# A change to a kernel

A Trainium2 kernel in raw Bass. Each change is traced through the code before it is run; then its result is given, and at the end why.

## The inputs

From the reference program:

~~~python
kernel_name = 'mk_xattn_ffn_d2_seqx_r4_0936c1'
~~~

The reference program's inputs, by name, type and shape:

~~~text
x: float32 [4, 512, 512]
ctx_2048: float32 [4, 1601, 512]
mask_BxS2_ik0: int32 [4, 1601]
L0_xattn_wq: float32 [512, 512]
L0_xattn_bq: float32 [512]
L0_xattn_wkv: float32 [1024, 512]
L0_xattn_bkv: float32 [1024]
L0_xattn_wp: float32 [512, 512]
L0_xattn_bp: float32 [512]
L0_ffn_W1: float32 [2048, 512]
L0_ffn_W2: float32 [512, 2048]
L1_xattn_Wq: float32 [512, 512]
L1_xattn_bq: float32 [512]
L1_xattn_Wk: float32 [512, 512]
L1_xattn_bk: float32 [512]
L1_xattn_Wv: float32 [512, 512]
L1_xattn_bv: float32 [512]
L1_xattn_Wo: float32 [512, 512]
L1_xattn_bo: float32 [512]
L1_xattn_ln_gamma: float32 [512]
L1_xattn_ln_beta: float32 [512]
L1_xattn_residual_scale: float32 []
L1_ffn_W_up: float32 [512, 512]
L1_ffn_W_down: float32 [512, 512]
L1_ffn_W_gate: float32 [8, 512]
L1_ffn_W_expert: float32 [512, 512]
~~~

## The kernel

This version passes the check below. Parts that the changes do not touch are left out, as marked.

~~~python
from contextlib import ExitStack
from itertools import chain
import concourse.bass as bass
from concourse import mybir
F32 = mybir.dt.float32
F32R = mybir.dt.float32r
BF16 = mybir.dt.bfloat16
I32 = mybir.dt.int32
ALU = mybir.AluOpType
ACT = mybir.ActivationFunctionType
AX = mybir.AxisListType
P = 128
B, S, D, T, H, FF, NE = 4, 512, 512, 1601, 16, 2048, 8
DH = D // H
KT = D // P
# ... lines 16 to 19 left out
TT = -(-T // P)
TP = T + T % 2
TROWS = [min(P, T - P * i) for i in range(TT)]
# ... lines 23 to 28 left out
class Banks:
    def __init__(self, slots):
        self.slots, self.at, self.where = slots, -1, {}
        self.free, self.taken, self.turn = {s: None for s in slots}, {s: 0 for s in slots}, 0
    def take(self, key, among=None):
# ... lines 34 to 36 left out
        self.where[key] = self.at
# ... lines 38 to 40 left out
class Chain:
    def __init__(self, sem):
        self.sem, self.n = sem, 0
    def after(self, instruction):
        instruction.then_inc(self.sem, 1)
        self.n += 1
# ... lines 47 to 52 stand in the diff
    return dram[b].rearrange("(r p) d -> p r d", p=P)
class Norm:
    def __init__(self, sbuf, sem, tag):
        self.stats = sbuf(f"stats_{tag}", [P, RT, 6])
        self.mv = sbuf(f"mv_{tag}", [P, RT, 2])
        self.ve = sbuf(f"ve_{tag}", [P, RT])
        self.r = sbuf(f"r_{tag}", [P, RT])
        self.t = sbuf(f"t_{tag}", [P, RT])
        self.var_ready, self.root_ready = sem(f"var_ready_{tag}"), sem(f"root_ready_{tag}")
def build(nc, a, out):
    with ExitStack() as stack:
        V, A, M, G, Y = nc.vector, nc.scalar, nc.tensor, nc.gpsimd, nc.sync
        psum = stack.enter_context(nc.psum_tensor("psum", [P, 8, 512], F32))
        bank = lambda i: psum[:, i, :]
        def allocator(scope):
            return lambda name, shape, dt=F32: scope.enter_context(nc.sbuf_tensor(name, shape, dt))
        def same_place(sbuf, first, second):
            with ExitStack() as brief:
                one = allocator(brief)(*first)
            two = sbuf(*second)
            return one, two
# ... lines 74 to 80 left out
        v_rows = [scratch(f"v_rows{n}", (B, TT * P, D)) for n in range(2)]
# ... lines 82 to 90 left out
        def opened(scope):
            mine = []
            def sem(name):
                mine.append(scope.enter_context(nc.semaphore(name)))
                return mine[-1]
# ... lines 96 to 101 left out
        def load(dst, src, sem):
            dst, src = (x.bitcast(F32) if x.dtype == F32R else x for x in (dst, src))
            Y.dma_start(dst, src).then_inc(sem, 16)
        store = load
        def products(dst, terms, start=True, stop=True):
            for n, (lhs, rhs) in enumerate(terms):
                m = M.matmul(dst, lhs, rhs, start=start and n == 0, stop=stop and n == len(terms) - 1)
            return m
        def transposes(dst, rows, k):
            for r in range(RT):
                m = M.transpose(dst[:, r * P:(r + 1) * P], rows[:, r, k * P:(k + 1) * P], ident[:])
            return m
        def row_products(dst, columns):
            for r in range(RT):
                m = M.matmul(dst[:, r * P:(r + 1) * P], columns[:, r:r + 1].to_broadcast([P, P]), ident[:],
                             start=True, stop=True)
            return m
        def norm_on_dve(own, nm, rows, normed, turn, done):
# ... lines 120 to 126 left out
            V.tensor_scalar(nm.ve[:], nm.mv[:, :, 1], EPS, None, ALU.add).then_inc(nm.var_ready, 1)
# ... lines 128 to 134 left out
            s = own.after(V.tensor_scalar(nm.t[:], nm.t[:], -0.5, 1.5, ALU.mult, ALU.add))
# ... lines 136 to 150 left out
        def quantise_on_dve(own, rows, scale, recip, done):
# ... lines 152 to 163 left out
            s = own.after(V.tensor_scalar(rows[:], rows[:], -127.0, MAGIC, ALU.max, ALU.add))
# ... lines 165 to 171 left out
        G.affine_select(out=ident[:], in_=ident[:], compare_op=ALU.not_equal, fill=1.0,
                        base=0, pattern=[[-1, P]], channel_multiplier=1)
# ... lines 174 to 181 stand in the diff
                n = dram.shape[0] // P
                hi = sbuf(f"{name}_hi", [P, n, padded or width], F32R)
                lo = sbuf(f"{name}_lo", [P, n, padded or width], F32R)
                for k in range(n):
                    for c in range(0, width, 512):
                        w = min(512, width - c)
                        self.tiles.append((dram[k * P:(k + 1) * P, c:c + w], hi[:, k, c:c + w], lo[:, k, c:c + w], w))
                return hi, lo
# ... lines 190 to 199 stand in the diff
                i = j % len(self.stage)
                A.wait_ge(self.landed[i], 16 * (j // len(self.stage)) + 16)
# ... lines 202 to 223 stand in the diff
                sem, close = opened(scope)
                TILES = 2 * (NG * len(KCH) + TT)
                WP = 3
                raw = [context[:, k, :] for k in range(KT)]
# ... lines 228 to 234 stand in the diff
                bq = sbuf("q0_bq", [P, KT])
                parts = [sbuf(f"q0_part{j}", [P, S], F32R) for j in range(2)]
# ... lines 237 to 239 left out
                kt_hi = [sbuf(f"kt_hi{i}", [P, TP], F32R) for i in range(2)]
                kt_lo = [sbuf(f"kt_lo{i}", [P, TP], F32R) for i in range(2)]
# ... lines 242 to 268 stand in the diff
                           *(d[NG * c:NG * (c + 1), :, k, :].rearrange("f p c -> p f c") for d in (w1_hi_d, w1_lo_d)))
                          for c in range(FF // D) for k in range(KT)]
                halved += [(a["w2_t"][f * P:(f + 1) * P, :], w2_hi_d[f], w2_lo_d[f]) for f in range(FT)]
                halved += [(a["wq1_t"][k * P:(k + 1) * P, :], wq_hi_d[k], wq_lo_d[k]) for k in range(KT)]
# ... lines 273 to 277 left out
                kv_banks, q_banks = Banks(range(6)), Banks((6, 7))
# ... lines 279 to 293 left out
                def v_index(b, n, t):
                    return (b * 2 + n) * TT + t
# ... lines 296 to 299 left out
                def k_terms(n, g, k, c0, cw):
                    w_hi, w_lo = wk[n]
# ... lines 302 to 307 left out
                def pe_program():
                    def weight_turns():
                        for _ in range(LATE - 1):
# ... lines 311 to 382 left out
                    for b in range(B):
# ... lines 384 to 386 left out
                        for c in range(len(KCH)):
                            slot, free = kv_banks.take(tile_index(b, 0, c), among=kv_slots(b))
                            if free:
                                M.wait_ge(*free)
                            kv_banks.freed_by(evicted, tile_index(b, 0, c) + 1)
# ... lines 392 to 398 stand in the diff
                                             start=k == 0, stop=k == KT - 1)
                                if k == KT - 1:
# ... lines 401 to 407 stand in the diff
                                        continue
                                    i = tile_index(b, n, g * len(KCH) + c)
                                    slot, free = kv_banks.take(i, among=kv_slots(b))
# ... lines 411 to 416 left out
                                    kv_banks.freed_by(evicted, i + 1)
                                    next(side, None)
# ... lines 419 to 425 stand in the diff
                                if free:
                                    M.wait_ge(*free)
                                terms = []
                                for k in range(KT):
                                    terms += three(c_hi[:, k, t * P:t * P + height], c_lo[:, k, t * P:t * P + height],
                                                   w_hi[:, k, :], w_lo[:, k, :])
                                products(bank(slot)[0:height, :], terms).then_inc(tile_done, 1)
                                kv_banks.freed_by(evicted, i + 1)
                                next(side, None)
                                next(more, None)
                        for _ in chain(side, more):
                            pass
                def act_program():
                    def weight_turns():
                        for _ in range(LATE - 1):
                            yield
                        for k in range(KT):
# ... lines 443 to 451 stand in the diff
                            yield
                            A.wait_ge(h_landed, 16 * (n + 1))
                            if n:
                                A.wait_ge(h_stored, 32 * n)
                            A.activation(h_hi[:], h_raw[:], ACT.Copy).then_inc(h_hi_done, 1)
                            for _ in range(JOB_TICKS - 2):
                                yield
# ... lines 459 to 466 left out
                    def q_of(b):
                        for _ in range(query_ticks(b) if b else 24 - 3):
# ... lines 469 to 475 stand in the diff
                            A.wait_ge(wp_stored, 32)
                        A.activation(step_row[:], bank(q_banks.where["step", b]), ACT.Copy).then_inc(stepped, 1)
# ... lines 478 to 480 left out
                        for k in range(KT):
                            A.wait_ge(turned_ps, KT * job(b) + k + 1)
                            A.activation(xq_t[:, k, :], bank(q_banks.where["turn", b, k]),
                                         ACT.Copy).then_inc(turned, 1)
                            yield
                    def projection_weight():
# ... lines 487 to 489 left out
                        for k in range(KT):
                            A.wait_ge(turned_ps, KT * WP + k + 1)
                            A.activation(xq_t[:, k, :], bank(q_banks.where["wp", k]), ACT.Copy).then_inc(turned, 1)
                            yield
# ... lines 494 to 500 stand in the diff
                        if b:
# ... lines 502 to 508 stand in the diff
                                A.activation(c_hi[:, k, c0:end], raw[k][:, c0:end], ACT.Copy).then_inc(ctx_hi_done, 1)
                        if b == 0:
                            A.wait_ge(biases, 16 * 5)
                        for n in range(2):
                            for g in range(NG):
# ... lines 514 to 516 left out
                                for c, (c0, cw) in enumerate(KCH):
                                    i = tile_index(b, n, g * len(KCH) + c)
                                    A.wait_ge(tile_done, i + 1)
                                    A.activation(kt_hi[s][:, c0:c0 + cw], bank(kv_banks.where[i])[:, 0:cw],
                                                 ACT.Identity, bias=bk[n][:, g:g + 1]).then_inc(k_hi_done, 1)
                                    if n or g:
                                        next(more, None)
                                        next(side, None)
                                        next(beside, None)
                            for t in range(TT):
                                next(side, None)
                                next(beside, None)
                        for _ in side:
                            pass
                    for _ in beside:
                        pass
                def dve_program():
                    def weight_turns():
                        V.wait_ge(rows_landed, 16)
# ... lines 536 to 544 stand in the diff
                            yield
                            V.wait_ge(h_hi_done, n + 1)
                            V.tensor_tensor(h_lo[:], h_raw[:], f32(h_hi[:]), ALU.subtract).then_inc(h_lo_done, 1)
                            for _ in range(JOB_TICKS - 2):
                                yield
                    def q_of(b):
# ... lines 551 to 561 left out
                        for g in range(NG):
# ... lines 563 to 566 left out
                            V.scalar_tensor_tensor(out=full[:], in0=bank(q_banks.where["q", b, g]),
                                                   scalar=w_step[:, g:g + 1], in1=step_row[:],
# ... lines 569 to 572 left out
                            s = own.after(V.tensor_scalar(parts[0][:], full[:], bq[:, g:g + 1], None, ALU.add))
                            V.wait_ge(own.sem, s)
                            V.scalar_tensor_tensor(out=parts[1][:], in0=full[:], scalar=bq[:, g:g + 1],
                                                   in1=f32(parts[0][:]), op0=ALU.add,
# ... lines 577 to 591 left out
                                yield
                    V.tensor_reduce(pick[96:128, :], ident[96:128, 96:104].rearrange("p (j two) -> p j two", two=2),
# ... lines 594 to 600 stand in the diff
                        if b:
# ... lines 602 to 608 stand in the diff
                                V.tensor_tensor(c_lo[:, k, c0:end], raw[k][:, c0:end], f32(c_hi[:, k, c0:end]),
                                                ALU.subtract).then_inc(ctx_lo_done, 1)
                        if b == 0:
                            V.wait_ge(biases, 16 * 5)
                        for n in range(2):
                            for g in range(NG):
# ... lines 615 to 617 left out
                                for c, (c0, cw) in enumerate(KCH):
                                    i = tile_index(b, n, g * len(KCH) + c)
                                    V.wait_ge(k_hi_done, k_index(b, n, g, c) + 1)
                                    V.scalar_tensor_tensor(
                                        out=kt_lo[s][:, c0:c0 + cw], in0=bank(kv_banks.where[i])[:, 0:cw],
                                        scalar=bk[n][:, g:g + 1], in1=f32(kt_hi[s][:, c0:c0 + cw]),
                                        op0=ALU.add, op1=ALU.subtract).then_inc(evicted, 1)
                                    if n or g:
                                        next(side, None)
# ... lines 627 to 640 stand in the diff
                                next(more, None)
                        for _ in chain(side, more):
                            pass
# ... lines 644 to 670 stand in the diff
                                yield
                        Y.wait_ge(turned_ps, KT * max(job(b), 1))
# ... lines 673 to 675 left out
                        for g in range(NG):
                            u = b * NG + g
                            Y.wait_ge(q_split, u + 1)
                            store(q_hi[0][u], parts[0][:], q_stored)
                            store(q_lo[0][u], parts[1][:], q_stored)
# ... lines 681 to 685 left out
                        if b == WP - 2:
# ... lines 687 to 689 left out
                            store(wp_t_d, xq_t[:], wp_stored)
                            Y.wait_ge(w_row_done, 1)
                            store(wp_row_d, step_row[:], wp_stored)
                    def load_keys(u, landed):
                        for quarter in range(3):
                            part = slice(quarter * DH, (quarter + 1) * DH)
                            load(next_k[u][part, :, :], (k_hi, k_lo, k_hi)[quarter][0][u].rearrange("(j d) t -> d j t", d=DH),
# ... lines 697 to 699 left out
                    def load_queries(u, landed):
                        for quarter in range(3):
                            part = slice(quarter * DH, (quarter + 1) * DH)
                            load(next_q[u][part, :, :], (q_hi, q_hi, q_lo)[quarter][0][u].rearrange("(j d) t -> d j t", d=DH),
                                 landed)
                    def next_units():
# ... lines 706 to 714 left out
                            yield
                        Y.wait_ge(tile_done, tile_index(B - 1, 1, 0))
# ... lines 717 to 732 stand in the diff
                        next(side, None)
                        for n in range(2):
                            for g in range(NG):
                                u, s = k_turn(b, n, g), k_turn(b, n, g) % 2
                                for _ in range(len(KCH) - 1):
                                    next(side, None)
                                    next(more, None)
                                    if n or g:
                                        next(beside, None)
                                Y.wait_ge(k_hi_done, k_index(b, n, g, 3) + 1)
                                store(k_hi[n][b * NG + g], kt_hi[s][:], k_stored[s])
                                Y.wait_ge(evicted, tile_index(b, n, g * len(KCH) + 3) + 1)
                                store(k_lo[n][b * NG + g], kt_lo[s][:], k_stored[s])
# ... lines 746 to 748 left out
                                next(side, None)
                                next(more, None)
                                if n or g:
                                    next(beside, None)
# ... lines 753 to 759 stand in the diff
                        for _ in chain(side, more):
                            pass
                    for _ in beside:
# ... lines 763 to 770 stand in the diff
                    Y.wait_ge(unit_1_landed, 16 * 6)
# ... lines 772 to 777 left out
        def attention_0(next_k, next_q, win_max):
            NQ, NSLOT, NPROBS, LAG, CLOSE_AT, TURN_AT, WINDOWS = 3, 3, 8, 2, 4, 11, 3
            LAST_SUM = 1
            with ExitStack() as scope:
# ... lines 782 to 785 left out
                v_st = [sbuf(f"v_st0{s}", [P, TT, P]) for s in range(2)]
# ... lines 787 to 807 left out
                def tile(u, t):
                    return u * TT + t
# ... lines 810 to 828 left out
                def steps():
                    for i in range(UNITS * TT + LAG):
                        u, t = divmod(i, TT)
                        vu, vt = divmod(i - LAG, TT)
                        yield (u, t) if u < UNITS else None, (vu, vt) if vu >= 0 else None
                def pe_program():
# ... lines 835 to 856 left out
                    def closing(u):
# ... lines 858 to 860 left out
                        for w, src in enumerate((acc_sb, den_sb)):
                            for r in range(RT):
                                m = M.transpose(window(slot)[:, w, r * P:(r + 1) * P], src[:, r * P:(r + 1) * P],
# ... lines 864 to 878 left out
                    def values(u, t):
# ... lines 880 to 885 left out
                        for j in range(HPG):
                            m = M.matmul(acc[j * DH:(j + 1) * DH, :], v_st[u % 2][0:rows, t, j * DH:(j + 1) * DH],
                                         pr[0:rows, j, :], start=(t == 0), stop=(t == TT - 1))
# ... lines 889 to 891 left out
                        if t == TT - 1:
# ... lines 893 to 935 left out
                def act_program():
                    def exps(u, t):
                        rows, i = TROWS[t], tile(u, t)
                        if i >= NPROBS:
                            A.wait_ge(tile_read, i - NPROBS + 1)
                            pu, pt = divmod(i - NPROBS, TT)
                            if pt < pooled_tiles(pu):
                                A.wait_ge(pool_added, pool_reads(pu, pt))
                        for j in range(HPG):
                            A.wait_ge(scored, score(u, t, j) + 1)
                            A.activation(probs[i % NPROBS][0:rows, j, :],
                                         bank(score_banks.where["score", u, t, j])[0:rows, :], ACT.Exp,
# ... lines 948 to 956 left out
                    for now, behind in steps():
                        if now:
                            exps(*now)
                        if behind and behind[1] == TT - 1:
# ... lines 961 to 964 left out
                def dve_program():
                    def max_of(u, i):
                        j, r, c = window_of(i)
                        V.wait_ge(max_ps, max_window(u, i) + 1)
                        V.tensor_reduce(win_max[:, r, j, c:c + 1], window(windows.where["max", u, i])[:, :, 0:MV],
                                        AX.XY, ALU.max).then_inc(max_done, 1)
                    def turn(u):
# ... lines 972 to 979 left out
                        V.tensor_reduce(max_cols[:, :, 97:104:2], max_pair[:], AX.X, ALU.add,
                                        negate=True).then_inc(columns, 1)
                    def spread(u):
                        V.wait_ge(turned_ps, u + 1)
                        for j in range(0, HPG, 2):
                            V.tensor_copy(q_st[u % NSLOT][96:128, j:j + 2, :],
                                          window(windows.where["turn", u])[96:128, 0:1, :].to_broadcast([DH, 2, S])
# ... lines 987 to 1016 left out
                def pool_program():
                    for u in range(UNITS):
                        for k in range(1, pooled_tiles(u)):
                            G.wait_ge(exp_done, score(u, k, HPG))
                            if k == 1:
                                if u >= 2:
                                    G.wait_ge(summed, u - 1)
                                before = probs[tile(u, 0) % NPROBS]
                            else:
                                G.wait_ge(pool_added, adds(u) + k - 1)
                                before = pooled[u % 2]
                            G.tensor_tensor(pooled[u % 2][:], before[:], probs[tile(u, k) % NPROBS][:],
                                            ALU.add).then_inc(pool_added, 1)
# ... lines 1030 to 1068 left out
        def ffn_0_and_q_projection_1(early_k, x_hi, x_lo, v_view, mask_i, bound):
            with ExitStack() as scope:
# ... lines 1071 to 1114 left out
                def pe_program():
# ... lines 1116 to 1201 left out
                    for b in range(B):
                        sides = [projected(b + 1) if b + 1 < B else iter(()), queries(b - 1) if b else iter(())]
# ... lines 1204 to 1219 left out
                def act_program():
                    def projected(b):
                        for _ in range(8):
                            yield
                        for k in range(KT):
# ... lines 1225 to 1227 left out
                            A.activation(oq_t[:, k, :], bank(hidden.where["q", b, k]), ACT.Copy).then_inc(q_turned, 1)
# ... lines 1229 to 1267 left out
                    for b in range(B):
                        sides = [projected(b + 1) if b + 1 < B else iter(()), queries(b - 1) if b else iter(())]
# ... lines 1270 to 1284 left out
                def dve_program():
                    def projected(b):
# ... lines 1287 to 1292 left out
                        for r in range(RT):
# ... lines 1294 to 1307 left out
                            V.tensor_tensor(now[:, r, :], now[:, r, :], y[r % 2][:], ALU.add).then_inc(y_done, 1)
# ... lines 1309 to 1358 left out
                    for b in range(B):
                        sides = [projected(b + 1) if b + 1 < B else iter(()), queries(b - 1) if b else iter(())]
# ... lines 1361 to 1373 left out
                        for r in range(RT):
                            V.wait_ge(summed, b * RT + r + 1)
                            V.tensor_tensor(rows[b % 2][:, r, :], bank(4 + r), rows[b % 2][:, r, :],
                                            ALU.add).then_inc(added, 1)
# ... lines 1378 to 1387 left out
                def sp_program():
# ... lines 1389 to 1436 left out
                    for quarter in range(4):
                        part = slice(quarter * DH, (quarter + 1) * DH)
# ... lines 1439 to 1462 left out
        def attention_1(early_k, early_q, early_v, bound):
            n, NQ = 1, 4
            POOLED = [0, 1, 3, 5, 7, 9, 11]
            FIRST_SUM, LAG, W, NPROBS, CLOSE = 2, 2, 2, 5, 8
            HALVES = HPG // W
            with ExitStack() as scope:
# ... lines 1469 to 1591 left out
                def act_program():
                    def exps(u, t, half):
                        rows, i = TROWS[t], tile(u, t)
                        dst = probs[i % NPROBS][0:rows, half * W:half * W + W, :]
                        A.wait_ge(clipped, score(u, t, half) + 1)
                        A.activation(dst, dst, ACT.Exp, scale=1.0 / ROOT).then_inc(exp_done, 1)
# ... lines 1598 to 1609 left out
                def dve_program():
                    def closing(u):
# ... lines 1612 to 1620 left out
                        V.scalar_tensor_tensor(out=rec[:], in0=unity[:], scalar=2.0 - 1e-8, in1=rec[:],
                                               op0=ALU.add, op1=ALU.mult).then_inc(inverted, 1)
# ... lines 1623 to 1653 left out
                def pool_program():
                    for u in range(UNITS):
                        for k in range(1, len(POOLED)):
# ... lines 1657 to 1659 left out
                            if k == 1:
                                if u:
                                    G.wait_ge(summed, u)
                                before = probs[tile(u, POOLED[0]) % NPROBS]
                            else:
                                G.wait_ge(pool_added, adds(u) + k - 1)
                                before = pooled
                            G.tensor_tensor(pooled[:], before[:], this[:], ALU.add).then_inc(pool_added, 1)
# ... lines 1668 to 1702 left out
        def out_projection_and_ffn_1():
            with ExitStack() as scope:
# ... lines 1705 to 1713 left out
                h_hi, h_lo = sbuf("f1_h_hi", [P, KT, S], F32R), sbuf("f1_h_lo", [P, KT, S], F32R)
# ... lines 1715 to 1718 left out
                weights = SplitWeights(sem, [residual[:, r, :] for r in range(RT)] +
# ... lines 1720 to 1742 left out
                def pe_program():
# ... lines 1744 to 1775 left out
                    weights.wait_on_pe(NWO)
# ... lines 1777 to 1779 left out
                    weights.wait_on_pe(NW)
                    for b in range(B):
# ... lines 1782 to 1811 left out
                        for r in range(RT):
# ... lines 1813 to 1815 left out
                            products(ps, of_rows(r, h_hi, h_lo, wd_hi, wd_lo)).then_inc(down_ps, 1)
# ... lines 1817 to 1822 left out
                def act_program():
# ... lines 1824 to 1849 left out
                    for b in range(B):
                        if b:
                            A.wait_ge(stored, 16 * b)
                        else:
                            weights.wait_staged(A)
# ... lines 1855 to 1861 left out
                        A.activation(logits_t[:], bank(banks.where["g", b]), ACT.Copy).then_inc(g_copied, 1)
# ... lines 1863 to 1865 left out
                        for f in range(KT):
                            A.wait_ge(up_ps, b * KT + f + 1)
                            A.activation(h_hi[:, f, :], bank(banks.where["up", b, f]), ACT.Relu).then_inc(h_hi_done, 1)
# ... lines 1869 to 1876 left out
                def dve_program():
                    def projected(b):
# ... lines 1879 to 1887 left out
                        for r in range(RT):
                            V.wait_ge(d_ps, b * RT + r + 1)
                            V.tensor_tensor(delta[:, r, :], bank(banks.where["d", b, r]), bo[:],
                                            ALU.add).then_inc(d_read, 1)
# ... lines 1892 to 1898 left out
                        for r in range(RT):
                            s = own.after(V.tensor_tensor(delta[:, r, :], delta[:, r, :], gamma[:], ALU.mult))
                            V.wait_ge(own.sem, s)
                            V.tensor_tensor(rows[:, r, :], rows[:, r, :], delta[:, r, :], ALU.add).then_inc(x_done, 1)
# ... lines 1903 to 1924 left out
                    for b in range(B):
# ... lines 1926 to 1961 left out
                        for r in range(RT):
                            V.wait_ge(ex_ps, b * RT + r + 1)
                            V.scalar_tensor_tensor(out=residual[:, r, :], in0=bank(banks.where["ex", b, r]),
                                                   scalar=weight[:, r:r + 1], in1=residual[:, r, :], op0=ALU.mult,
                                                   op1=ALU.add).then_inc(ex_read, 1)
                            advance(side, 3)
                        for r in range(RT):
# ... lines 1969 to 1971 left out
                            V.tensor_tensor(residual[:, r, :], bank(banks.where["down", b, r]), residual[:, r, :],
                                            ALU.add).then_inc(added, 1)
# ... lines 1974 to 1978 left out
                def pool_program():
                    def projected(b):
                        G.wait_ge(x_landed, 16 * (b + 1))
                        for r in range(RT):
                            G.tensor_tensor(rows[:, r, :], rows[:, r, :], beta[:], ALU.add).then_inc(beta_added, 1)
# ... lines 1984 to 2076 left out
~~~

## The check

Each version is built for the chip and then run in the instruction-level simulator with its race detector on. The run must end, and the outputs must be finite and agree with the reference within bounds. A version can fail by a data race, a semaphore race, a deadlock, NaN or inf, wrong values, a read of memory that it has not written, or a refusal by the build. The simulator fills memory that was never written with NaN and refuses most reads of bytes that still belong to an earlier tile.

## Change 1, to the kernel above

~~~diff
--- before.py
+++ after.py
@@ -47,6 +47,10 @@
         return self.n
 def f32(ap):
     return ap.bitcast(F32)
+def together(*sides):
+    while sides:
+        sides = [side for side in sides if next(side, sides) is None]
+        yield
 def three(l_hi, l_lo, r_hi, r_lo):
     return [(l_hi, r_hi), (l_hi, r_lo), (l_lo, r_hi)]
 def rows_of(dram, b):
@@ -174,8 +178,8 @@
         V.memset(minus_half[:], -0.5)
         nc.all_engine_barrier()
         class SplitWeights:
-            def __init__(self, sem, stage, tag):
-                self.stage, self.tiles = stage, []
+            def __init__(self, sem, stage, tag, pool=True):
+                self.stage, self.tiles, self.turns = stage, [], 2 if pool else 1
                 self.landed = [sem(f"{tag}_landed{i}") for i in range(len(stage))]
                 self.hi_done, self.lo_dve, self.lo_pool = sem(f"{tag}_hi"), sem(f"{tag}_lo_dve"), sem(f"{tag}_lo_pool")
             def add(self, sbuf, name, dram, width, padded=None):
@@ -190,10 +194,10 @@
             def on_sp(self, j):
                 src, _, _, w = self.tiles[j]
                 i, before = j % len(self.stage), j - len(self.stage)
-                if before >= 0 and before % 2:
+                if before >= 0 and before % self.turns:
                     Y.wait_ge(self.lo_pool, before // 2 + 1)
                 elif before >= 0:
-                    Y.wait_ge(self.lo_dve, before // 2 + 1)
+                    Y.wait_ge(self.lo_dve, before // self.turns + 1)
                 load(self.stage[i][:, 0:w], src, self.landed[i])
             def on_act(self, j):
                 _, hi, _, w = self.tiles[j]
@@ -202,22 +206,24 @@
                 A.activation(hi, self.stage[i][:, 0:w], ACT.Copy).then_inc(self.hi_done, 1)
             def on_dve(self, j):
                 _, hi, lo, w = self.tiles[j]
-                if j % 2 == 0:
+                if j % self.turns == 0:
                     V.wait_ge(self.hi_done, j + 1)
                     V.tensor_tensor(lo, self.stage[j % len(self.stage)][:, 0:w], f32(hi),
                                     ALU.subtract).then_inc(self.lo_dve, 1)
             def on_pool(self, j):
                 _, hi, lo, w = self.tiles[j]
-                if j % 2:
+                if j % self.turns:
                     G.wait_ge(self.hi_done, j + 1)
                     G.tensor_tensor(lo, self.stage[j % len(self.stage)][:, 0:w], f32(hi),
                                     ALU.subtract).then_inc(self.lo_pool, 1)
+            def wait_count(self, engine, count):
+                engine.wait_ge(self.lo_dve, -(-count // self.turns))
+                if self.turns == 2 and count > 1:
+                    engine.wait_ge(self.lo_pool, count // 2)
             def wait_staged(self, engine):
-                engine.wait_ge(self.lo_dve, (len(self.tiles) + 1) // 2)
-                engine.wait_ge(self.lo_pool, len(self.tiles) // 2)
+                self.wait_count(engine, len(self.tiles))
             def wait_on_pe(self, count):
-                M.wait_ge(self.lo_dve, (count + 1) // 2)
-                M.wait_ge(self.lo_pool, count // 2)
+                self.wait_count(M, count)
         def kv_and_q_projection(context, rows, next_k, next_q, win_max):
             with ExitStack() as scope:
                 sbuf = allocator(scope)
@@ -228,7 +234,8 @@
                 spare = next_k[1][:].rearrange("p j t -> p (j t)")
                 spare = [spare[:, i * KT * D:(i + 1) * KT * D].rearrange("p (k c) -> p k c", c=D) for i in range(3)]
                 layer_0 = {"wk0_hi": spare[0], "wk0_lo": spare[1], "wv0_hi": spare[2], "wv0_lo": next_q[1][:]}
-                v_out = [sbuf(f"v_out{i}", [P, D]) for i in range(4)]
+                NV = 3
+                v_out = [sbuf(f"v_out{i}", [P, D]) for i in range(NV)]
                 full, step_row = sbuf("q0_full", [P, S]), sbuf("q0_step_row", [P, S])
                 step, recip = sbuf("q0_step", [P, RT]), sbuf("q0_recip", [P, RT])
                 xq_t = sbuf("q0_xq_t", [P, KT, S], BF16)
@@ -242,27 +249,26 @@
                 bk = [sbuf(f"bk{n}", [P, KT]) for n in range(2)]
                 bv = [sbuf(f"bv{n}", [P, D]) for n in range(2)]
                 nm = Norm(sbuf, sem, "q0")
-                weights = SplitWeights(sem, v_out + [full, step_row], "wa")
+                h_raw, h_hi, h_lo = sbuf("h_raw", [P, D]), sbuf("h_hi", [P, D], F32R), sbuf("h_lo", [P, D], F32R)
+                weights = [SplitWeights(sem, v_out + [h_raw], "wa"), SplitWeights(sem, [full, step_row], "wb", pool=False)]
                 wk, wv = [], []
                 for n, (kd, vd) in enumerate(((a["wkv0_t"][:, 0:D], a["wkv0_t"][:, D:2 * D]), (a["wk1_t"], a["wv1_t"]))):
                     place = sbuf if n else lambda name, shape, dt: layer_0[name]
-                    wk.append(weights.add(place, f"wk{n}", kd, D))
-                    wv.append(weights.add(place, f"wv{n}", vd, D))
+                    wk.append(weights[n].add(place, f"wk{n}", kd, D))
+                    wv.append(weights[n].add(place, f"wv{n}", vd, D))
                 own = Chain(sem("dve_own"))
                 biases, padded = sem("biases"), sem("padded")
                 ctx_landed = [sem(f"ctx_landed{k}") for k in range(KT)]
                 ctx_hi_done, ctx_lo_done = sem("ctx_hi_done"), sem("ctx_lo_done")
                 tile_done, k_hi_done, evicted = sem("tile_done"), sem("k_hi_done"), sem("evicted")
                 k_stored = [sem(f"k_stored{i}") for i in range(2)]
-                v_stored = [sem(f"v_stored{i}") for i in range(4)]
+                v_stored = [sem(f"v_stored{i}") for i in range(NV)]
                 rows_landed, normed, coded = sem("rows_landed"), sem("normed"), sem("coded")
                 stepped_ps, stepped = sem("stepped_ps"), sem("stepped")
                 turned_ps, turned = sem("turned_ps"), sem("turned")
                 w_row_ps, w_row_done, wp_stored = sem("w_row_ps"), sem("w_row_done"), sem("wp_stored")
                 p_step, p_recip = sbuf("wp0_scale", [P, KT]), sbuf("wp0_recip", [P, KT])
-                FIRST_JOB, JOB_TICKS, LATE = 12, 4, 10
-                h_hi = sbuf("h_hi", [P, D], F32R)
-                h_raw, h_lo = same_place(sbuf, ("h_raw", [P, D]), ("h_lo", [P, D], F32R))
+                FIRST_JOB, JOB_TICKS, LATE = 18, 4, 10
                 h_landed, h_hi_done, h_lo_done, h_stored = sem("h_landed"), sem("h_hi_done"), sem("h_lo_done"), sem("h_stored")
                 four = lambda ap: ap.rearrange("p (f c) -> p f c", c=P)
                 halved = [(a["w1_t"][k * P:(k + 1) * P, c * D:(c + 1) * D],
@@ -392,7 +398,7 @@
                             first.append(slot)
                         for k in range(KT):
                             if b == 0:
-                                weights.wait_on_pe(k + 1)
+                                weights[0].wait_on_pe(k + 1)
                             for c, (c0, cw) in enumerate(KCH):
                                 M.wait_ge(ctx_lo_done, split_index(b, k, c) + 1)
                                 m = products(bank(first[c])[:, 0:cw], k_terms(0, 0, k, c0, cw),
@@ -401,7 +407,7 @@
                                     m.then_inc(tile_done, 1)
                         for n in range(2):
                             if b == 0:
-                                weights.wait_on_pe((2 * n + 1) * KT)
+                                weights[n].wait_on_pe(KT)
                             for g in range(NG):
                                 for c, (c0, cw) in enumerate(KCH):
                                     if n == g == 0:
@@ -419,7 +425,7 @@
                                     next(more, None)
                             w_hi, w_lo = wv[n]
                             if b == 0:
-                                weights.wait_on_pe((2 * n + 2) * KT)
+                                weights[n].wait_on_pe(2 * KT)
                             for t, height in enumerate(TROWS):
                                 i = tile_index(b, n, NG * len(KCH) + t)
                                 slot, free = kv_banks.take(i, among=kv_slots(b))
@@ -443,9 +449,20 @@
                             A.wait_ge(turned_ps, k + 1)
                             A.activation(wt[:, k, :], bank(q_banks.where["wq", k]), ACT.Copy).then_inc(turned, 1)
                             yield
+                    def values_weight():
+                        for j in range(KT, 2 * KT):
+                            yield
+                            yield
+                            weights[0].on_act(j)
+                    def weights_1():
+                        for _ in range(8):
+                            yield
+                        for j in range(2 * KT):
+                            yield
+                            yield
+                            weights[1].on_act(j)
                     def halves():
-                        for j in range(KT, len(weights.tiles)):
-                            weights.on_act(j)
+                        for _ in range(FIRST_JOB):
                             yield
                         for n in range(len(halved)):
                             yield
@@ -469,7 +486,7 @@
                             yield
                         A.wait_ge(stepped_ps, b + 1)
                         if b == 0:
-                            weights.wait_staged(A)
+                            weights[1].wait_staged(A)
                         if b:
                             A.wait_ge(q_scaled, b * NG)
                         if b == WP - 1:
@@ -494,7 +511,7 @@
                         A.wait_ge(q_scaled, (WP - 1) * NG)
                         A.wait_ge(w_row_ps, 1)
                         A.activation(step_row[:], bank(q_banks.where["w_row"]), ACT.Copy).then_inc(w_row_done, 1)
-                    beside = halves()
+                    beside = together(values_weight(), weights_1(), halves())
                     for b in range(B):
                         side = side_work(b, weight_turns, q_of, projection_weight)
                         more = picks() if b == B - 1 else iter(())
@@ -502,7 +519,7 @@
                             A.wait_ge(tile_done, b * TILES)
                         for k in range(KT):
                             if b == 0:
-                                weights.on_act(k)
+                                weights[0].on_act(k)
                             A.wait_ge(ctx_landed[k], 16 * b + 16)
                             for c0, cw in KCH:
                                 end = min(c0 + cw, T)
@@ -536,9 +553,20 @@
                         yield from quantise_on_dve(own, rows, w_step, w_recip, coded)
                         for _ in range(LATE - 5):
                             yield
+                    def values_weight():
+                        for j in range(KT, 2 * KT):
+                            yield
+                            yield
+                            weights[0].on_dve(j)
+                    def weights_1():
+                        for _ in range(8):
+                            yield
+                        for j in range(2 * KT):
+                            yield
+                            yield
+                            weights[1].on_dve(j)
                     def halves():
-                        for j in range(KT, len(weights.tiles)):
-                            weights.on_dve(j)
+                        for _ in range(FIRST_JOB):
                             yield
                         for n in range(len(halved)):
                             yield
@@ -594,7 +622,7 @@
                                     AX.X, ALU.add).then_inc(picked, 1)
                     V.memset(f32(c_hi[:, :, T:TP]), 0.0).then_inc(padded, 1)
                     V.memset(f32(c_lo[:, :, T:TP]), 0.0).then_inc(padded, 1)
-                    beside = halves()
+                    beside = together(values_weight(), weights_1(), halves())
                     for b in range(B):
                         side = side_work(b, weight_turns, q_of, projection_weight)
                         more = maxima() if b == B - 1 else iter(())
@@ -602,7 +630,7 @@
                             V.wait_ge(tile_done, b * TILES)
                         for k in range(KT):
                             if b == 0:
-                                weights.on_dve(k)
+                                weights[0].on_dve(k)
                             for c, (c0, cw) in enumerate(KCH):
                                 end = min(c0 + cw, T)
                                 V.wait_ge(ctx_hi_done, split_index(b, k, c) + 1)
@@ -627,14 +655,14 @@
                                         next(beside, None)
                                         next(more, None)
                             if b == n == 0:
-                                weights.wait_staged(V)
+                                weights[0].wait_staged(V)
                             for t, height in enumerate(TROWS):
                                 i = tile_index(b, n, NG * len(KCH) + t)
                                 v = v_index(b, n, t)
                                 V.wait_ge(tile_done, i + 1)
-                                if v >= 4:
-                                    V.wait_ge(v_stored[v % 4], 16 * (v // 4))
-                                V.tensor_tensor(v_out[v % 4][0:height, :], bank(kv_banks.where[i])[0:height, :],
+                                if v >= NV:
+                                    V.wait_ge(v_stored[v % NV], 16 * (v // NV))
+                                V.tensor_tensor(v_out[v % NV][0:height, :], bank(kv_banks.where[i])[0:height, :],
                                                 bv[n][0:height, :], ALU.add).then_inc(evicted, 1)
                                 next(side, None)
                                 next(beside, None)
@@ -644,27 +672,35 @@
                     for _ in beside:
                         pass
                 def pool_program():
-                    for j in range(len(weights.tiles)):
-                        weights.on_pool(j)
+                    for j in range(2 * KT):
+                        weights[0].on_pool(j)
                     for b in range(B):
                         root_on_pool(nm, b)
                 def sp_program():
+                    def weights_1():
+                        for _ in range(4):
+                            yield
+                        for j in range(2 * KT):
+                            if j == 2:
+                                for _ in range(7):
+                                    yield
+                            if j >= 2:
+                                yield
+                                yield
+                            weights[1].on_sp(j)
                     def halves():
-                        for j in range(len(weights.stage), len(weights.tiles)):
-                            weights.on_sp(j)
-                            yield
-                        for _ in range(FIRST_JOB - len(weights.tiles) + len(weights.stage)):
-                            yield
-                        for n, (src, hi, lo) in enumerate(halved):
-                            if n:
-                                Y.wait_ge(h_stored, 32 * n)
+                        for _ in range(FIRST_JOB):
+                            yield
+                        weights[0].wait_staged(Y)
+                        for n, (src, _, _) in enumerate(halved):
                             load(h_raw[:], src, h_landed)
                             for _ in range(JOB_TICKS - 1):
                                 yield
                             Y.wait_ge(h_lo_done, n + 1)
-                            for dst, part in ((hi, h_hi), (lo, h_lo)):
+                            for dst, part in zip(halved[n][1:], (h_hi, h_lo)):
                                 store(dst, four(part[:]) if len(dst.shape) == 3 else part[:], h_stored)
-                            yield
+                            if n == 0:
+                                yield
                     def q_of(b):
                         if b == 0:
                             for _ in range(LATE + 6):
@@ -717,16 +753,16 @@
                         yield from load_keys(1, unit_1_landed)
                         load_queries(1, unit_1_landed)
                     for k in range(KT):
-                        weights.on_sp(k)
+                        weights[0].on_sp(k)
                         load(raw[k][:], a["ctx_t"][0][k * P:(k + 1) * P, :], ctx_landed[k])
                     load(bq[:], a["bq0"], biases)
                     for n in range(2):
                         load(bk[n][:], a[f"bk{n}"], biases)
                         load(bv[n][:], a[f"bv{n}"].partition_broadcast(P), biases)
                     load(rows[:], a["wq0"].rearrange("(r p) d -> p r d", p=P), rows_landed)
-                    for j in range(KT, len(weights.stage)):
-                        weights.on_sp(j)
-                    beside = halves()
+                    for j in range(KT, 2 * KT):
+                        weights[0].on_sp(j)
+                    beside = together(weights_1(), halves())
                     for b in range(B):
                         side = q_of(b)
                         more = next_units() if b == B - 1 else iter(())
@@ -753,7 +789,7 @@
                             for t, height in enumerate(TROWS):
                                 v = v_index(b, n, t)
                                 Y.wait_ge(evicted, tile_index(b, n, NG * len(KCH) + t) + 1)
-                                store(v_rows[n][b][t * P:t * P + height, :], v_out[v % 4][0:height, :], v_stored[v % 4])
+                                store(v_rows[n][b][t * P:t * P + height, :], v_out[v % NV][0:height, :], v_stored[v % NV])
                                 next(side, None)
                                 next(more, None)
                                 next(beside, None)
@@ -763,8 +799,8 @@
                         pass
                     for s in range(2):
                         Y.wait_ge(k_stored[s], 32 * B * NG)
-                    for s in range(4):
-                        Y.wait_ge(v_stored[s], 16 * (B * 2 * TT // 4))
+                    for s in range(NV):
+                        Y.wait_ge(v_stored[s], 16 * len(range(s, B * 2 * TT, NV)))
                     Y.wait_ge(q_stored, 32 * UNITS)
                     Y.wait_ge(wp_stored, 32)
                     Y.wait_ge(h_stored, 32 * len(halved))
~~~

### Trace

Step 1. Hunks in order.
- `together`: steps several generators per tick, dropping the exhausted ones.
- `SplitWeights`: `turns` 2 or 1; `on_sp`, `on_dve`, `on_pool` and the waits go by it; `wait_count` is new.
- Buffers: `NV = 3` for `v_out` (was 4); `h_raw`, `h_hi`, `h_lo` all separate; `weights[0]` staged in `v_out` + `h_raw`, `weights[1]` in `full`, `step_row` without Pool; `FIRST_JOB` 12 to 18.
- PE: waits go to `weights[0]` or `weights[n]`.
- ACT and DVE: `beside` is `together(values_weight(), weights_1(), halves())`.
- Pool: 8 tiles of `weights[0]`.
- SP: `weights_1` paced; `halves` loses `Y.wait_ge(h_stored, 32 * n)`, gains `weights[0].wait_staged(Y)`, and its closing `yield` stands under `if n == 0`.
- SP stores and final waits go by `NV`.

Step 2. `together`: does an exhausted side stop correctly? `next(side, sides)` returns the list, which is not None, so it is dropped. A live generator yields None. One call gives each live side one `next`. Closed.

Step 3. `wait_count`, turns 2. Count 1: lo_dve 1 only. Count 4: 2 and 2. Count 8: 4 and 4. DVE takes even tiles and Pool odd ones, so these match. With turns 1, `j % 1` is 0: every tile goes to DVE, and count 8 waits for lo_dve 8. `before % 1` is 0, so `on_sp` waits for lo_dve `before + 1`. Consistent.

Step 4. Ticks of `beside`, with four KCH chunks (stores wait on chunk index 3), four groups (DH = 32, a group of P columns) and TT = 13. On ACT, DVE and SP the key part ticks only `if n or g`. So for b = 0: n = 0, g = 1..3 are ticks 1 to 12; n = 0 values are 13 to 25; n = 1 keys are 26 to 41; n = 1 values are 42 to 54.

Step 5. Is `weights[0]` done before `v_out` is overwritten? `values_weight` yields twice per tile, so tile 4 comes at tick 3 and tile 7 at tick 9, inside the 12 key ticks. Then `weights[0].wait_staged(V)` stands before the first value tile. SP loads tiles 4 to 7 before its loop, waiting on lo counts from tiles 0 to 3, which DVE makes in the k loop and Pool in its own loop. This closes.

Step 6. Is `weights[1]` circular? ACT and DVE handle tile j at tick 11 + 2j, the last at tick 25. SP loads tiles 0 and 1 at tick 5, and tile j from 2 on at tick 10 + 2j: tile 2 at 14 after lo_dve 1 (DVE tick 11), tile 7 at 24 after lo_dve 6 (DVE tick 21). Each consumer follows its load by at least a tick. PE needs 4 before the n = 1 keys and 8 before its values; DVE reaches 8 at tick 25. The reuse of `step_row` is guarded by `weights[1].wait_staged(A)`. Its position depends on `side_work`, which is left out; with `weight_turns` (13 ticks) ahead of 21 more, it falls after tick 25.

Step 7. `h_raw`, `h_hi`, `h_lo`: is the removed `h_stored` wait needed? The next `load(h_raw[:], ...)` follows `Y.wait_ge(h_lo_done, n + 1)`, and `h_lo` no longer shares those bytes. ACT still waits for `h_stored` 32n before `h_hi`, and DVE waits for `h_hi_done` before `h_lo`. The data are ordered. `weights[0].wait_staged(Y)` covers the staging use of `h_raw`.

Step 8. Pacing of `halves`: do the engines keep step? On ACT and DVE a job is two `yield` lines (the last of the hunk, then the one printed after it), the work, then `JOB_TICKS - 2` = 2 yields: period 4. After 18 yields, job 0 runs at call 21 and job n at 21 + 4n.
On SP, call 19 loads job 0 and yields at 19, 20, 21. Call 22 waits for `h_lo_done` 1, stores, and yields once because n is 0. Call 23 loads job 1; call 26 waits for job 1, stores, and loads job 2 in the same call, with no yield between. From there a job takes only 3 calls: the wait for job n stands at 23 + 3n.
The gap, DVE tick minus SP tick, is n - 2: jobs 0 and 1 are behind DVE, job 2 level at 29, and every later one ahead of it.

Step 9. Does the gap only make SP wait, or does it close a cycle?
- Job 3: SP at 32, DVE at 33, both in n = 1, g = 1. DVE needs nothing SP has still to store.
- Job 4: SP at 35, DVE at 37, both in g = 2. The key slot there needs the g = 0 store, already issued.
- Job 5: SP at 38, DVE at 41, both in g = 3. The slot needs the g = 1 store, already issued.
- Job 6: SP at 41, the last tick of g = 3, after its key stores; it waits for `h_lo_done` 7. DVE makes that at tick 45, after the eviction of value tile t = 3 (t = 0 ends with tick 42).
For n = 1, t = 3, v = 13 + 3 = 16. DVE runs `V.wait_ge(v_stored[v % NV], 16 * (v // NV))`, that is `v_stored[1]` at 80. Slot 1 carries v = 1, 4, 7, 10, 13, so the fifth store, of v = 13, is required. SP issues that store at t = 0 of the n = 1 values, after tick 41, where it is blocked.

So SP waits for DVE's job 6, and DVE waits for SP's store of v = 13. No other engine increments either semaphore. ACT can finish `h_hi` of job 6, since its load went out at SP call 38, but that does not move DVE. PE then stalls on `evicted`. At least 36 jobs are listed (16 + 16 + 4), so job 6 exists. A shift of a tick or two in a left-out line would not help: the gap grows by one per job, while three `v_out` slots bound the slack.

Step 10. Remaining places. The final `v_stored` waits: 104 tiles over 3 slots give 35, 35, 34, as `len(range(s, B * 2 * TT, NV))` counts. The space change is one `v_out` fewer (2 KiB per partition) against a separate `h_lo` (2 KiB), so net zero. Pool's loop covers exactly the 8 tiles of `weights[0]`. The operands of `SplitWeights` are SBUF tiles on DVE and Pool, with no PSUM for Pool. None fails.

Step 11. Weighing. The data ordering holds, but SP's 3-tick jobs outrun the 4-tick jobs of ACT and DVE, and at job 6 in b = 0 the waits close a cycle through the three `v_out` slots. The queues' instruction order is fixed, so this would occur on every schedule. No earlier fault was found. The forecast is a deadlock.

Verdict before the run: it deadlocks (chance of passing: 4 in 100).

### Result

The version deadlocked.

~~~text
DeadlockException: Deadlock detected!
simulate(): machine quiescent with 43 timeline(s) still parked — deadlock:
  core 0 I-3666: parked on SemWait { wait: SyncWait { sync_type: semaphore, id: 142, ant_name: Some("h_landed"), wait_mode: sem_ge_imm, wait_value: Some(128), wait_reg: None }, receive_overhead_ns: 4 }
  core 0 I-4349: parked on SemWait { wait: SyncWait { sync_type: semaphore, id: 149, ant_name: Some("q_stored"), wait_mode: sem_ge_imm, wait_value: Some(64), wait_reg: None }, receive_overhead_ns: 11 }
  core 0 I-5312: parked on SemWait { wait: SyncWait { sync_type: semaphore, id: 101, ant_name: Some("var_ready_q0"), wait_mode: sem_ge_imm, wait_value: Some(2), wait_reg: None }, receive_overhead_ns: 35 }
  core 0 I-5452: parked on SemWait { wait: SyncWait { sync_type: semaphore, id: 144, ant_name: Some("h_lo_done"), wait_mode: sem_ge_imm, wait_value: Some(7), wait_reg: None }, receive_overhead_ns: 0 }
  core 0 I-865: parked on SemWait { wait: SyncWait { sync_type: semaphore, id: 126, ant_name: Some("evicted"), wait_mode: sem_ge_imm, wait_value: Some(49), wait_reg: None }, receive_overhead_ns: 29 }
[cut]
~~~

## Trying a fix

Step 9 found this: SP parks on `h_lo_done` 7, job 6, and ACT on `h_landed` 128, job 7's load. The DVE wait is likely `q_stored` 64, met before step 9's `v_stored[1]`. The list is cut. The repair must restore SP's fourth tick per job.

~~~diff
--- before.py
+++ after.py
@@ -700,6 +700,5 @@
                             for dst, part in zip(halved[n][1:], (h_hi, h_lo)):
                                 store(dst, four(part[:]) if len(dst.shape) == 3 else part[:], h_stored)
-                            if n == 0:
-                                yield
+                            yield
                     def q_of(b):
                         if b == 0:
~~~

With the closing `yield` on every job, SP loads job n at call 19 + 4n and waits at 22 + 4n, one tick after DVE's 21 + 4n and three after the load. These gaps equal those of the passing kernel, shifted by six ticks. Three `v_out` slots and the separate `h_lo` stay. The patch adds no count and no space. The remaining risk is a second fault in later batches or left-out query work that the early stop hid. Chance of passing: 90 in 100.

The patched version passed the check.

The pass confirms that giving SP back its closing `yield` removes the cycle. The patched version was not run on a chip. The patch cures the fault: it adds no wait, and it gives up only SP's three-call pace, part of the change. The run does not settle which DVE wait closed the cycle: `q_stored` 64 as DVE's, met before `v_stored[1]`, rests on left-out lines. No other printed place has this slip.

## Why change 1 failed

The deciding rule comes from the code: each engine's waits stand in one fixed program order, so a queue that waits for a later job of another engine must not still owe that engine a store that it needs first.

Before the change, an unconditional `yield` closed each SP job. It held SP's wait one call behind DVE's work on that job, so every store due before that work was already issued. A chip would hang too; the Trainium skill's page on debugging hangs lists unsatisfiable semaphore waits as a cause.

The trace in hindsight. Step 8 decided it, and step 9 picked the right job.

Step 9's return edge, "DVE waits for SP's store of v = 13", is not what the printed message shows. With `evicted` 49 unmet, tile t = 3 is not evicted, so DVE is stopped no later than that tile. The parked `q_stored` wait, likely DVE's, stands in left-out lines. The `v_stored[1]` wait at 80 would also be unmet, since SP had not issued that store. Step 11 repeats the edge in "through the three `v_out` slots".

Step 8 is false in "is n - 2" for job 0: 21 minus 22 is -1; the formula holds from job 1.

Step 6's placing of the `step_row` wait rested on the left-out `side_work`. The patched version's pass shows that this wait closes no cycle.

To carry over. When a change moves or conditions a `yield` in generators that pace several engines, recount each engine's calls per job for n = 0, 1 and 2, and find the first job at which the waiting engine overtakes its producer. For that job and each later one, list every store the waiting queue still owes that producer, query stores included: here SP overtakes at job 3, and the cycle closes only at job 6.
